# A change to a kernel

A Trainium2 kernel in Tile. Each change is traced through the code before it is run; then its result is given, and at the end why.

## The kernel

This version passes the check below. Parts that the changes do not touch are left out, as marked.

~~~python
import math
from contextlib import ExitStack
import concourse.bass as bass
import concourse.tile as tile
from concourse import mybir
from concourse._compat import with_exitstack
from concourse.masks import make_identity
F32 = mybir.dt.float32
BF16 = mybir.dt.bfloat16
I32 = mybir.dt.int32
AF = mybir.ActivationFunctionType
ALU = mybir.AluOpType
AX = mybir.AxisListType
PSUM = bass.MemoryType.PSUM
DRAM = bass.MemoryType.DRAM
P = 128
GN = 4
GE = 4
AHEAD = 3
TE = 18
UE = 9
EPS = 1e-5
SLOPE = 0.2
TOP_K = 2
CAPACITY_FACTOR = 1.25
@with_exitstack
def gnn_ffn_kernel(ctx: ExitStack, tc: tile.TileContext, x, src, dst, W, att_src, att_dst, bias,
                   g_gamma, g_beta, Wr, br, W1, b1, W2, b2, f_gamma, f_beta, out):
    nc = tc.nc
    N, D = x.shape
# ... lines 31 to 33 left out
    NX, _, F = W1.shape
    KD = D // P
    KF = F // P
    KH = HC // P
    C1 = C + 1
    MW = H * C1
    TW = MW + H
    NT = -(-N // P)
    NA = (NT + 1) * P
    groups = [list(range(t, min(t + GN, NT))) for t in range(0, NT, GN)]
    def rows(t):
        return min(P, N - t * P)
    ctx.enter_context(tc.manual_schedule())
    keep = ctx.enter_context(tc.tile_pool(name="keep", bufs=1))
    dram = ctx.enter_context(tc.tile_pool(name="dram", bufs=1, space=DRAM))
# ... lines 49 to 54 stand in the diff
        full = [t for t in ts if rows(t) == P]
        got = []
        if full:
            a = t2d[full[0] * P:(full[-1] + 1) * P, 0:w]
            got.append((P, 0, len(full), a.rearrange("(c p) d -> p c d", p=P)))
        if len(full) < len(ts):
            t = ts[-1]
            a = t2d[t * P:t * P + rows(t), 0:w]
            got.append((rows(t), len(full), len(ts), a.rearrange("(c p) d -> p c d", c=1)))
        return got
    def spans(ts):
        full = [t for t in ts if rows(t) == P]
        got = [(P, 0, len(full))] if full else []
        if len(full) < len(ts):
            got.append((rows(ts[-1]), len(full), len(ts)))
        return got
    def across(v, n):
        return bass.AP(tensor=v.tensor, offset=v.offset, ap=[[0, P], [1, n]])
    first = ExitStack()
    once = first.enter_context(tc.tile_pool(name="once", bufs=1))
    early = ExitStack()
    pa1 = early.enter_context(tc.tile_pool(name="pa1", bufs=1))
    W_sb = pa1.tile([P, KD, HC], F32, name="W_sb")
    nc.scalar.dma_start(W_sb, W.rearrange("(k p) f -> p k f", p=P))
    att_c = pa1.tile([P, 2, KH], F32, name="att_c")
    for s, att in enumerate((att_src, att_dst)):
        with nc.allow_non_contiguous_dma(reason="one value of each row"):
            nc.scalar.dma_start(att_c[:, s, :], bass.AP(tensor=att.tensor, offset=att.offset,
                                                        ap=[[1, P], [P, KH]]))
    def load_rows(pool, name, of, ts, bufs):
        got = pool.tile([P, GN, D], F32, name=name, bufs=bufs)
        for r, c0, c1, a in node_rows(of, ts, D):
            nc.sync.dma_start(got[:r, c0:c1, :], a)
        return got
    pa = early.enter_context(tc.tile_pool(name="pa", bufs=3))
    xg = {i: load_rows(pa, "xa", x, ts, 5) for i, ts in enumerate(groups[:4])}
# ... lines 91 to 94 left out
    FAR = 2 * N + 2 * P
    drow_i = pa1.tile([P, CE], I32, name="drow_i")
    nc.gpsimd.memset(drow_i, FAR)
    at = 0
# ... lines 99 to 109 left out
    with nc.allow_non_contiguous_dma(reason="one target of each row"):
        for col, at, row0, n in ((0, 0, 0, NC_), (1, CE - 1, 0, NC_ - 1), (1, E - 1, NC_ - 1, 1),
                                 (2, CE, 0, NC_ - 1), (3, CE - 1, 0, NC_ - 1)):
# ... lines 113 to 116 left out
    vec = {}
    for name, v in (("bias", bias), ("gg", g_gamma), ("gb", g_beta), ("fg", f_gamma), ("fb", f_beta)):
        vec[name] = keep.tile([P, D], F32, name=f"v_{name}")
        nc.sync.dma_start(vec[name], across(v, D))
    Wr_sb = keep.tile([P, KD, NX], F32, name="Wr_sb")
# ... lines 122 to 128 left out
    ident = keep.tile([P, P], F32, name="ident")
    make_identity(nc, ident)
# ... lines 131 to 146 left out
    w1s = keep.tile([P, TOP_K, KD, F], F32, name="w1s")
    w2s = keep.tile([P, TOP_K, KF, D], F32, name="w2s")
    b1c = keep.tile([P, KF, TOP_K], F32, name="b1c")
    b2c = keep.tile([P, KD, TOP_K], F32, name="b2c")
    chosen = keep.tile([1, TOP_K + 1, NX], F32, name="chosen")
    def moments(pool, mv, ts, get):
        bn = pool.tile([P, GN, 6], F32, name="bn")
        for j, t in enumerate(ts):
            r = rows(t)
            nc.vector.bn_stats(bn[:r, j, :], get(j, r))
            nc.vector.bn_aggr(mv[:r, j, :], bn[:r, j, :])
    def inverse_std(pool, rstd, mv, ts):
        std = pool.tile([P, GN], F32, name="std")
        for r, c0, c1 in spans(ts):
            nc.scalar.activation(std[:r, c0:c1], mv[:r, c0:c1, 1], AF.Sqrt, bias=eps[:r])
            nc.vector.reciprocal(rstd[:r, c0:c1], std[:r, c0:c1])
    def norm_stats(pool, mv, rstd, ts, get):
        moments(pool, mv, ts, get)
        inverse_std(pool, rstd, mv, ts)
# ... lines 166 to 170 left out
    nc.vector.tensor_scalar(prow, pcol, 1.0, None, op0=ALU.add)
    nc.gpsimd.tensor_copy(t3_all[:, :, 6 * H], prow.to_broadcast([P, NT]))
    psa = early.enter_context(tc.tile_pool(name="psa", bufs=2, space=PSUM))
# ... lines 174 to 179 left out
    for k in range(KH):
        pw = psa.tile([P, 2, D], F32, name="pT")
        for d in range(KD):
            nc.tensor.transpose(pw[:, 0, d * P:(d + 1) * P], W_sb[:, d, k * P:(k + 1) * P], ident)
        nc.vector.tensor_copy(WT[:, k, :], pw[:, 0, :])
    WE = pa1.tile([P, KD, HC + 2 * H], F32, name="WE")
    nc.vector.tensor_copy(WE[:, :, :HC], W_sb)
    for d in range(KD):
        pw = psa.tile([P, 2, D], F32, name="pT")
# ... lines 189 to 195 left out
    def row_stats(q):
        if q >= len(pairs):
            return
        g, ts = q // PG, groups[q // PG]
        if q % PG == 0:
            if g not in xg:
                xg[g] = load_rows(pa, "xa", x, ts, 5)
            stats[g] = (pa.tile([P, GN, 2], F32, name="mv"), pa.tile([P, GN], F32, name="rstd"),
                        pa.tile([P, GN, 6], F32, name="bn"))
        mv, rstd, bn = stats[g]
        for t in pairs[q]:
            r, j = rows(t), t % GN
            nc.vector.bn_stats(bn[:r, j, :], xg[g][:r, j, :])
            nc.vector.bn_aggr(mv[:r, j, :], bn[:r, j, :])
        if pairs[q][-1] == ts[-1]:
            inverse_std(pa, rstd, mv, ts)
    def normed(q):
# ... lines 213 to 215 left out
        mv, rstd, _ = stats[g]
        xns[q] = pa.tile([P, 2, D], F32, name="xn")
        for i, t in enumerate(pairs[q]):
            r, j = rows(t), t % GN
            nc.vector.tensor_scalar(xns[q][:r, i, :], xg[g][:r, j, :], mv[:r, j, 0:1],
                                    rstd[:r, j:j + 1], op0=ALU.subtract, op1=ALU.mult)
        if pairs[q][-1] == groups[g][-1]:
            del stats[g], xg[g]
            if g + 4 < len(groups):
                xg[g + 4] = load_rows(pa, "xa", x, groups[g + 4], 5)
    def transposed(q):
        if q >= len(pairs):
            return
        pT = psa.tile([P, 2, D], F32, name="pT")
        xn = xns.pop(q)
        for i, t in enumerate(pairs[q]):
            r = rows(t)
            for d in range(KD):
                nc.tensor.transpose(pT[:, i, d * P:d * P + r], xn[:r, i, d * P:(d + 1) * P],
                                    ident[:r, :r])
        xTs[q] = pa.tile([P, 2, KD, P], F32, name="xT")
        pv = pT.rearrange("p i (d q) -> p i d q", d=KD)
        for r, c0, c1 in spans(pairs[q]):
            nc.scalar.copy(xTs[q][:, c0:c1, :, :r], pv[:, c0:c1, :, :r])
    def products(q):
        g, ts = q // PG, groups[q // PG]
# ... lines 242 to 245 left out
        xT = xTs.pop(q)
        for i, t in enumerate(pairs[q]):
            r = rows(t)
            for d in range(KD):
                nc.tensor.matmul(ph[:r, i, :HC + 2 * H], xT[:, i, d, :r], WE[:, d, :],
                                 start=(d == 0), stop=(d == KD - 1))
        t0 = pairs[q][0]
        j0 = t0 % GN
        for r, c0, c1 in spans(pairs[q]):
# ... lines 255 to 258 left out
        if pairs[q][-1] == ts[-1]:
            for r, c0, c1 in spans(ts):
# ... lines 261 to 264 left out
            for r, c0, c1, a in node_rows(table, ts, TW):
                nc.sync.dma_start(a, tb[:r, c0:c1, :])
            del tbs[g]
    def target_values(t0, t1):
        n = t1 - t0
        tg = tg_all[:, t0:t1, :]
        z = pa.tile([P, n, H], F32, name="z", bufs=1)
        nc.vector.tensor_copy(tg[:, :, :H], ad_all[:, t0:t1, H:])
        nc.vector.tensor_add(z, ad_all[:, t0:t1, :H], ad_all[:, t0:t1, H:])
        nc.vector.scalar_tensor_tensor(tg[:, :, H:], z, SLOPE, z, op0=ALU.mult, op1=ALU.max)
        left = tg
        for i in range(3):
            part = t3_all[:, t0:t1, 2 * H * i:2 * H * (i + 1)]
            nc.vector.tensor_copy(part, left)
            if i < 2:
                rest = pa.tile([P, n, 2 * H], F32, name=f"rest{i}", bufs=1)
                nc.vector.tensor_sub(rest, left, part)
                left = rest
    def tables(others):
# ... lines 284 to 291 left out
        for q in range(steps):
# ... lines 293 to 296 left out
            next(others, None)
# ... lines 298 to 301 left out
        for _ in others:
            pass
        target_values(done, NT)
    stat = keep.tile([P, NT, 3], F32, name="stat")
    mean = keep.tile([1, D], F32, name="mean")
    sm0 = keep.tile([1, D + 1], F32, name="sm0")
    def node_tiles(pool, ts, *sources):
        a = [pool.tile([P, GN, MW], F32, name=f"a{i}") for i in range(len(sources))]
        for a_s, a_d in zip(a, sources):
            for r, c0, c1, a_r in node_rows(a_d, ts, MW):
                nc.sync.dma_start(a_s[:r, c0:c1, :], a_r)
        xc = pool.tile([P, GN, D + 1], F32, name="xc")
# ... lines 314 to 320 stand in the diff
            av = a0[:r, c0:c1, :].rearrange("p t (h c) -> p t h c", h=H)
            nc.vector.tensor_scalar(den[:r, c0:c1, :], av[:, :, :, C], 1e-16, None, op0=ALU.add)
            nc.vector.reciprocal(den[:r, c0:c1, :], den[:r, c0:c1, :])
        yield
        o = (pool1 or pool).tile([P, GN, D], F32, name="o")
        ob = (pool1 or pool).tile([P, GN, D], F32, name="ob")
        for r, c0, c1 in spans(ts):
            n = c1 - c0
            av = a0[:r, c0:c1, :].rearrange("p t (h c) -> p t h c", h=H)
            nc.vector.tensor_tensor(
                o[:r, c0:c1, :].rearrange("p t (h c) -> p t h c", h=H), av[:, :, :, :C],
                den[:r, c0:c1, :, None].to_broadcast([r, n, H, C]), ALU.mult)
            nc.vector.tensor_add(ob[:r, c0:c1, :], o[:r, c0:c1, :],
                                 vec["bias"][:r, None, :].to_broadcast([r, n, D]))
        yield
        mv = pool.tile([P, GN, 2], F32, name="mvc")
        moments(pool, mv, ts, lambda j, r: ob[:r, j, :])
# ... lines 338 to 340 left out
        inverse_std(pool, rstd, mv, ts)
        for r, c0, c1 in spans(ts):
            nc.vector.scalar_tensor_tensor(off[:r, c0:c1], mv[:r, c0:c1, 0], -1.0,
                                           rstd[:r, c0:c1], op0=ALU.mult, op1=ALU.mult)
        for j, t in enumerate(ts):
            r = rows(t)
            nc.scalar.activation(o[:r, j, :], ob[:r, j, :], AF.Identity, bias=off[:r, j:j + 1],
                                 scale=rstd[:r, j:j + 1])
        yield
        for r, c0, c1 in spans(ts):
            n = c1 - c0
            nc.vector.tensor_mul(ob[:r, c0:c1, :], o[:r, c0:c1, :],
                                 vec["gg"][:r, None, :].to_broadcast([r, n, D]))
            nc.vector.tensor_add(o[:r, c0:c1, :], ob[:r, c0:c1, :],
                                 vec["gb"][:r, None, :].to_broadcast([r, n, D]))
        yield
        mv2 = pool.tile([P, GN, 2], F32, name="mv2")
        for r, c0, c1 in spans(ts):
            nc.vector.scalar_tensor_tensor(
                xc[:r, c0:c1, :D], o[:r, c0:c1, :], 0.0, xc[:r, c0:c1, :D],
                op0=ALU.max, op1=ALU.add)
        moments(pool, mv2, ts, lambda j, r: xc[:r, j, :D])
        yield
        rstd2 = pool.tile([P, GN], F32, name="rstd2")
        inverse_std(pool, rstd2, mv2, ts)
        for r, c0, c1 in spans(ts):
            nc.vector.tensor_copy(stat[:r, t0 + c0:t0 + c1, 0], mv2[:r, c0:c1, 0])
            nc.vector.tensor_copy(stat[:r, t0 + c0:t0 + c1, 1], rstd2[:r, c0:c1])
            nc.vector.tensor_copy(xc[:r, c0:c1, D], mv2[:r, c0:c1, 0])
            nc.vector.scalar_tensor_tensor(stat[:r, t0 + c0:t0 + c1, 2], mv2[:r, c0:c1, 0], -1.0,
# ... lines 371 to 380 stand in the diff
        for d in range(KD):
            nc.tensor.matmul(p[:, d:d + 1], m[:, d * P:(d + 1) * P], ones_r[:, 0:1],
                             start=True, stop=True)
        yield
        mean_c = pool.tile([P, KD], F32, name=f"mean_c{name}")
        nc.vector.tensor_copy(mean_c, p[:, :KD])
        yield
        p_lg = p[:1, KD:KD + NX]
        for d in range(KD):
            nc.tensor.matmul(p_lg, mean_c[:, d:d + 1], Wr_sb[:, d, :],
                             start=(d == 0), stop=(d == KD - 1))
# ... lines 392 to 395 left out
    def best(pool, v, oh, name):
        vj = v[:, None, :].to_broadcast([1, NX, NX])
        ve = v[:, :, None].to_broadcast([1, NX, NX])
        gt, same, tied, ahead = (pool.tile([1, NX, NX], F32, name=f"{n}{name}")
                                 for n in ("gt", "same", "tied", "ahead"))
# ... lines 401 to 403 left out
        nc.vector.tensor_add(ahead, gt, tied)
        yield
        rank = pool.tile([1, NX], F32, name=f"rank{name}")
        nc.vector.tensor_reduce(rank, ahead, AX.X, ALU.add)
# ... lines 408 to 411 left out
    wrow_d = dram.tile([NT, CT], BF16, name="wrow_d")
    jrow = once.tile([P, P], F32, name="jrow")
    in_order = once.tile([1, 1], I32, name="in_order")
    pq = early.enter_context(tc.tile_pool(name="pq", bufs=1))
    psq = early.enter_context(tc.tile_pool(name="psq", bufs=1, space=PSUM))
    def stretches():
# ... lines 418 to 422 left out
        nc.vector.tensor_scalar(jrow, i_pj, prow, None, op0=ALU.add)
# ... lines 424 to 432 left out
        nc.vector.tensor_scalar(tcol, pcol, float(P), None, op0=ALU.mult)
# ... lines 434 to 443 left out
        nc.vector.tensor_reduce(bound, under, AX.X, ALU.add)
        nc.vector.tensor_scalar(bound, bound, float(P), None, op0=ALU.mult)
# ... lines 446 to 450 left out
        nc.vector.tensor_reduce(n_less, less, AX.X, ALU.add)
        yield
        here = pq.tile([P, NT], F32, name="here")
        nc.vector.tensor_scalar(here, first_f, bound, n_less, op0=ALU.is_equal, op1=ALU.mult)
# ... lines 455 to 457 left out
        nc.vector.scalar_tensor_tensor(here, past, float(CE), here, op0=ALU.mult, op1=ALU.max)
# ... lines 459 to 483 left out
        nc.vector.tensor_reduce(bad[:, 2:3], down[:, 1:], AX.X, ALU.add)
# ... lines 485 to 498 left out
        nc.vector.tensor_reduce(n_bad, many, AX.X, ALU.add)
# ... lines 500 to 508 left out
        for k0 in range(0, TE, 4):
            n = min(4, TE - k0)
            p_t = psq.tile([P, 4, P], F32, name="p_t")
            for k in range(n):
                nc.tensor.transpose(p_t[:, k, :NT], srow[:NT, (k0 + k) * P:(k0 + k + 1) * P],
                                    ident[:NT, :NT])
# ... lines 515 to 518 left out
    ewc = keep.tile([P, 3 * TOP_K], F32, name="ewc")
    hit = keep.tile([1, 1], I32, name="hit")
    def route(pool, p0):
        def row(name, *shape):
            return pool.tile([1, *shape], F32, name=f"r_{name}", bufs=1)
        lg = yield from logits(p0, pool, mean, "")
        def softmax(v, name):
            mx, sh, ex, sm, rc, res = (row(f"{name}{i}", n)
                                       for i, n in enumerate((1, NX, NX, 1, 1, NX)))
# ... lines 528 to 532 left out
            nc.vector.tensor_reduce(sm, ex, AX.X, ALU.add)
            nc.vector.reciprocal(rc, sm)
            nc.vector.tensor_scalar(res, ex, rc, None, op0=ALU.mult)
            return res
        rw = yield from softmax(lg, "sa")
        capacity = float(math.ceil(N * CAPACITY_FACTOR / NX))
        load = row("load", NX)
        nc.vector.tensor_scalar(load, rw, float(N), 1e-30, op0=ALU.mult, op1=ALU.max)
# ... lines 541 to 543 left out
        nc.vector.tensor_scalar(sc, il, capacity, 1.0, op0=ALU.mult, op1=ALU.min)
# ... lines 545 to 554 left out
        nc.vector.tensor_reduce(ew[:, :2 * TOP_K], prod, AX.X, ALU.add)
# ... lines 556 to 560 left out
        nc.vector.tensor_scalar(dn, ed, 1.0, None, op0=ALU.add)
# ... lines 562 to 564 left out
        nc.vector.tensor_scalar(wd, oh[:, 0, :], ew[:, 2:3], None, op0=ALU.mult)
        nc.vector.scalar_tensor_tensor(oh[:, 2, :], oh[:, 1, :], ew[:, 3:4], wd,
                                       op0=ALU.mult, op1=ALU.add)
# ... lines 568 to 575 left out
        nc.vector.tensor_reduce(right, lk, AX.X, ALU.add)
        nc.vector.tensor_copy(ew[:, 2 * TOP_K:], right[:, :TOP_K])
        nc.vector.tensor_scalar(hit, right[:, TOP_K:], float(TOP_K), None, op0=ALU.is_equal)
        yield
        p_ew = p0[:, 16:16 + 3 * TOP_K]
        nc.tensor.matmul(p_ew, ones_r, ew, start=True, stop=True)
        yield
        nc.vector.tensor_copy(ewc, p_ew)
    def by_tiles():
        AH = 2
        UW = UE * (6 * H + 1)
        units = [(t, k0) for t in range(NT) for k0 in range(0, TE, UE)]
# ... lines 588 to 600 stand in the diff
                got[u] = pwg.tile([P, UE, TW], F32, name="rows_w")
                for k in range(UE):
                    nc.gpsimd.indirect_dma_start(
                        out=got[u][:, k, :], out_offset=None, in_=table,
                        in_offset=bass.IndirectOffsetOnAxis(ap=src_c[:, k0 + k, t:t + 1], axis=0))
            def tile_rows(t):
                if t < NT:
                    wb[t] = pw.tile([P, CT], BF16, name="wb")
                    nc.sync.dma_start(wb[t], wrow_d[t:t + 1, :].to_broadcast([P, CT]))
            def across_rows(u):
                t, k0 = u
                ohT[u] = pw.tile([P, UE * P], BF16, name="ohT", bufs=3)
# ... lines 613 to 625 left out
            def weights(u):
                rs = got[u]
                av = ad[u][:, :UW].rearrange("p (k v) -> p k v", k=UE)
                adv = pw.tile([P, UE, 2 * H], F32, name="adv")
                nc.vector.tensor_reduce(
                    adv, av[:, :, :6 * H].rearrange("p k (s v) -> p k v s", s=3), AX.X, ALU.add)
# ... lines 632 to 634 left out
                nc.vector.scalar_tensor_tensor(z2, z, SLOPE, z, op0=ALU.mult, op1=ALU.max)
# ... lines 636 to 639 left out
            def edge_rows(u):
                av = ad[u][:, :UW].rearrange("p (k v) -> p k v", k=UE)
                oh[u] = pw.tile([P, UE, P], F32, name="oh")
                nc.vector.tensor_tensor(oh[u], jrow[:, None, :].to_broadcast([P, UE, P]),
                                        av[:, :, 6 * H:].to_broadcast([P, UE, P]), ALU.is_equal)
            def messages(u):
                ms[u] = pw.tile([P, UE, MW], F32, name="ms")
                w = ad.pop(u)[:, UW:].rearrange("p (k h) -> p k h", h=H)
                nc.vector.tensor_tensor(
                    ms[u].rearrange("p t (h c) -> p t h c", h=H),
                    got.pop(u)[:, :, :MW].rearrange("p t (h c) -> p t h c", h=H),
                    w[:, :, :, None].to_broadcast([P, UE, H, C1]), ALU.mult)
            def sums(u):
                t, k0 = u
                if k0 == 0:
                    po[t] = psw.tile([P, MW], F32, name="po_w")
                m, e = ms.pop(u), oh.pop(u)
                for k in range(UE):
                    nc.tensor.matmul(po[t], e[:, k, :], m[:, k, :], start=(k0 + k == 0),
                                     stop=(k0 + k == TE - 1))
            def node_sums(t):
                j, r = t % GN, rows(t)
# ... lines 662 to 668 stand in the diff
                lg = yield from logits(p, pe, mean0, "_l")
                yield
                yield from best(pe, lg, guess, "_l")
                yield
                prod = pe.tile([1, TOP_K, NX], F32, name="prod_l")
                for k in range(TOP_K):
                    nc.vector.tensor_mul(prod[:, k, :], guess[:, k, :], number)
                which = pe.tile([1, TOP_K], F32, name="which")
                nc.vector.tensor_reduce(which, prod, AX.X, ALU.add)
                which_i = pe.tile([1, TOP_K], I32, name="which_i")
# ... lines 679 to 681 left out
                for k in range(TOP_K):
# ... lines 683 to 686 left out
                    with nc.allow_non_contiguous_dma(reason="one row of biases"):
# ... lines 688 to 690 left out
            def experts(g):
                ts = groups[g]
                xe = load_rows(pe, "xe", x1, ts, 1)
                yield
                for j, t in enumerate(ts):
                    r = rows(t)
                    nc.scalar.activation(xe[:r, j, :], xe[:r, j, :], AF.Identity,
                                         bias=stat[:r, t, 2:3], scale=stat[:r, t, 1:2])
                yield
                n = sum(rows(t) for t in ts)
                pT = []
                for d in range(KD):
                    pT.append(psh.tile([P, GN * P], F32, name="ph_e"))
                    for j, t in enumerate(ts):
                        r = rows(t)
                        nc.tensor.transpose(pT[d][:, j * P:j * P + r],
                                            xe[:r, j, d * P:(d + 1) * P], ident[:r, :r])
                yield
                xT = pe.tile([P, KD, GN * P], F32, name="xT_e", bufs=2)
                for d in range(KD):
                    nc.scalar.copy(xT[:, d, :n], pT[d][:, :n])
                hT = pe.tile([P, TOP_K * KF, GN * P], F32, name="hT_e")
                ph = {}
                def hidden(m):
                    k, c = divmod(m, KF)
                    ph[m] = psh.tile([P, GN * P], F32, name="ph_e")
                    for d in range(KD):
                        nc.tensor.matmul(ph[m][:, :n], w1s[:, k, d, c * P:(c + 1) * P],
                                         xT[:, d, :n], start=(d == 0), stop=(d == KD - 1))
                def gelu(m):
                    k, c = divmod(m, KF)
                    nc.scalar.activation(hT[:, m, :n], ph.pop(m)[:, :n], AF.Gelu,
# ... lines 723 to 729 left out
                for k in range(TOP_K):
                    y = pe.tile([P, KD, GN * P], F32, name=f"y{k}_e")
                    for d in range(KD):
# ... lines 733 to 738 left out
                        nc.vector.scalar_tensor_tensor(y[:, d, :n], py[:, :n], b2c[:, d, k:k + 1],
                                                       xT[:, d, :n], op0=ALU.add, op1=ALU.add)
                    nc.sync.dma_start(both_rows(k, ts), y[:, :, :n])
            def further(chains):
                return [c for c in chains if next(c, chains) is None]
# ... lines 744 to 751 left out
            running, with_nodes, sought = [], {}, None
            EG = 7
            begun, free_at = 0, 0
            def forward(n):
                nonlocal running, sought, begun, free_at
                running = further(running)
                for g in [g for g, c in with_nodes.items() if c not in running]:
                    del with_nodes[g]
                    if g == 0:
                        sought = likely()
                        running.append(sought)
                if (sought is not None and sought not in running and free_at <= n <= U - 12
                        and begun < len(groups) and begun not in waiting
                        and begun not in with_nodes):
                    running.append(experts(begun))
                    begun, free_at = begun + 1, n + EG
            waiting = set(range(len(groups)))
            for n in range(U + 2):
                if n + AH < U:
                    gather(units[n + AH])
                if n < U:
                    t, k0 = units[n]
                    if k0 == 0 and t % GN == 0:
                        group[t // GN] = node_tiles(pcw, groups[t // GN], table)
# ... lines 776 to 779 left out
                    edge_rows(units[n])
                if n + 2 < U:
                    across_rows(units[n + 2])
                if n < U:
                    messages(units[n])
                if 1 <= n <= U:
                    sums(units[n - 1])
                if n > 1 and units[n - 2][1] + UE >= TE:
                    t = units[n - 2][0]
                    node_sums(t)
# ... lines 790 to 806 stand in the diff
                forward(n)
# ... lines 808 to 818 stand in the diff
                while chains or g < len(groups):
                    if g < len(groups) and n % EG == 0:
                        chains.append(experts(g))
                        g += 1
                    chains = further(chains)
                    n += 1
                    yield
            was_hit = nc.values_load(hit, min_val=0, max_val=1)
            with tc.If(was_hit != 0) as cmp:
                weighted_sums(pe, take, psm, ahead, others())
            with cmp.Else():
                general(pe, take, psh, psm)
    def by_scatter():
        with tc.tile_pool(name="pb1", bufs=1) as pb1, tc.tile_pool(name="pbg", bufs=AHEAD + 2) as pbg, \
                tc.tile_pool(name="pb", bufs=2) as pb, \
                tc.tile_pool(name="pss", bufs=2, space=PSUM) as pss, \
                tc.tile_pool(name="pso", bufs=4, space=PSUM) as pso:
            for ts in groups:
                for r, c0, c1, a in node_rows(target, ts, 2 * H):
# ... lines 838 to 845 left out
            nc.scalar.dma_start(acc[0][N:N + P, :], zero[:, :MW])
            for ts in groups:
                tc0 = pb.tile([P, GN, MW], F32, name="tc0")
                for (r, c0, c1, a), (_, _, _, a_o) in zip(node_rows(table, ts, MW),
                                                          node_rows(acc[0], ts, MW)):
                    nc.scalar.dma_start(tc0[:r, c0:c1, :], a)
                    nc.scalar.dma_start(a_o, tc0[:r, c0:c1, :])
            before = pb1.tile([P, P], F32, name="before")
            nc.vector.tensor_scalar(before, i_pj, 0.0, None, op0=ALU.is_lt)
            spare = pb1.tile([P, 1], F32, name="spare")
            nc.vector.tensor_scalar(spare, pcol, float(N), None, op0=ALU.add)
# ... lines 857 to 868 left out
            for r, c0, c1 in ((P, 0, TM), (ET, TM, TA)):
                if r and c1 > c0:
                    nc.vector.tensor_copy(dst_f[:r, c0:c1], dst_i[:r, c0:c1])
                    nc.vector.tensor_scalar(to_spare[:r, c0:c1], dst_f[:r, c0:c1], -1.0, spare[:r],
                                            op0=ALU.mult, op1=ALU.add)
            egroups = [(P, list(range(t, min(t + GE, TM)))) for t in range(0, TM, GE)]
            if ET:
                egroups.append((ET, [TM]))
            got = {}
            def gather(g, k):
# ... lines 879 to 881 left out
                if k == 0:
                    got[g] = (pbg.tile([P, GE, TW], F32, name="rows_s"),
                              pbg.tile([P, GE, 2 * H], F32, name="rows_t"))
                for to, table_, idx in ((got[g][0], table, src_i), (got[g][1], target, dst_i)):
                    nc.gpsimd.indirect_dma_start(
                        out=to[:r, k, :], out_offset=None, in_=table_,
                        in_offset=bass.IndirectOffsetOnAxis(ap=idx[:r, ts[k]:ts[k] + 1], axis=0))
            eq, where = {}, {}
            def equal_targets(g):
                r, ts = egroups[g]
                n, t0 = len(ts), ts[0]
                ps = pss.tile([P, GE, P], F32, name="ps")
                for k, t in enumerate(ts):
                    nc.tensor.transpose(ps[:, k, :r], dst_f[:r, t:t + 1].to_broadcast([r, P]),
                                        ident[:r, :r])
                eq[g] = pb.tile([P, GE, P], F32, name="eq", bufs=3)
                nc.vector.tensor_tensor(eq[g][:r, :n, :r], ps[:r, :n, :r],
                                        dst_f[:r, t0:t0 + n, None].to_broadcast([r, n, r]),
                                        ALU.is_equal)
                eb = pb.tile([P, GE, P], F32, name="eb")
                nc.vector.tensor_tensor(eb[:r, :n, :r], eq[g][:r, :n, :r],
                                        before[:r, None, :r].to_broadcast([r, n, r]), ALU.mult)
                cnt = pb.tile([P, GE], F32, name="cnt")
                nc.vector.tensor_reduce(cnt[:r, :n], eb[:r, :n, :r], AX.X, ALU.add)
                off = pb.tile([P, GE], F32, name="off")
                nc.vector.scalar_tensor_tensor(off[:r, :n], cnt[:r, :n], 0.0,
                                               to_spare[:r, t0:t0 + n], op0=ALU.is_gt, op1=ALU.mult)
                where[g] = pb.tile([P, GE], I32, name="where", bufs=3)
                nc.vector.tensor_tensor(where[g][:r, :n], off[:r, :n], dst_f[:r, t0:t0 + n], ALU.add)
            sums = {}
            def messages(g):
                r, ts = egroups[g]
                n = len(ts)
                rs, rt = got.pop(g)
# ... lines 916 to 918 left out
                nc.vector.scalar_tensor_tensor(z2[:r, :n], z[:r, :n], SLOPE, z[:r, :n],
                                               op0=ALU.mult, op1=ALU.max)
# ... lines 921 to 925 left out
                nc.vector.tensor_tensor(
                    ms[:r, :n].rearrange("p t (h c) -> p t h c", h=H),
                    rs[:r, :n, :MW].rearrange("p t (h c) -> p t h c", h=H),
                    pe[:r, :n, :, None].to_broadcast([r, n, H, C1]), ALU.mult)
                sums[g] = pb.tile([P, GE, MW], F32, name="sums", bufs=3)
                e = eq.pop(g)
# ... lines 932 to 935 left out
            def scatter(g, k):
# ... lines 937 to 939 left out
                nc.gpsimd.indirect_dma_start(
                    out=acc[ts[k] % 2],
                    out_offset=bass.IndirectOffsetOnAxis(ap=where[g][:r, k:k + 1], axis=0),
                    in_=sums[g][:r, k, :], in_offset=None, compute_op=ALU.add)
# ... lines 944 to 950 left out
                    equal_targets(g + 1)
                for k in range(GE):
                    if g + AHEAD < len(egroups):
                        gather(g + AHEAD, k)
                    scatter(g, k)
                del sums[g], where[g]
        with tc.tile_pool(name="pgc", bufs=2) as pgc, \
                tc.tile_pool(name="psg", bufs=1, space=PSUM) as psc:
            pm = psc.tile([1, D + 1], F32, name="pm")
            for ts in groups:
# ... lines 961 to 967 stand in the diff
            row_mean(mean, sm, N)
            for _ in route(pgc, psc.tile([P, D], F32, name="p_r")):
# ... lines 970 to 979 stand in the diff
        def take(kind):
            taken[kind] += 1
            return whole[:, kind, taken[kind] % SLOTS]
        return take
    def fill(to, of, ts):
        for r, c0, c1, a in node_rows(of, ts, D):
            nc.sync.dma_start(to[:r, c0:c1, :], a)
        return to
    def both_rows(k, ts):
# ... lines 989 to 995 stand in the diff
        ohc = pr.tile([NX, TOP_K + 1], F32, name="ohc")
        nc.vector.tensor_copy(ohc, p_oh[:NX, 0, :TOP_K + 1])
        wdc = pr.tile([NX, P], F32, name="wdc")
        nc.vector.tensor_copy(wdc, ohc[:, TOP_K:].to_broadcast([NX, P]))
        nc.tensor.matmul(p_oh[:, 1, :D], wdc, b2_sb, start=True, stop=True)
        b2w = pr.tile([P, D], F32, name="b2w")
        nc.vector.tensor_copy(b2w, p_oh[:, 1, :D])
        for w_s, w_d, kn in ((w1s, W1, KD), (w2s, W2, KF)):
            flat = w_d.rearrange("e r c -> (e r) c")
            for k in range(TOP_K):
                at = pr.tile([P, 1], F32, name="at")
                nc.vector.scalar_tensor_tensor(at, ewc[:, k:k + 1], float(kn * P), pcol,
                                               op0=ALU.mult, op1=ALU.add)
                for c in range(kn):
                    ix = pr.tile([P, 1], I32, name="ix")
                    nc.vector.tensor_scalar(ix, at, float(c * P), None, op0=ALU.add)
                    nc.gpsimd.indirect_dma_start(
                        out=w_s[:, k, c, :], out_offset=None, in_=flat,
                        in_offset=bass.IndirectOffsetOnAxis(ap=ix, axis=0))
# ... lines 1015 to 1021 stand in the diff
        nc.vector.tensor_copy(b1c, p_b1[:, 0, :KF * TOP_K].rearrange("p (c k) -> p c k", k=TOP_K))
        ready = {}
        def tokens(i):
            ts = groups[i]
            xd = fill(take(2), x1, ts)
            xf = take(0)
            for j, t in enumerate(ts):
                r = rows(t)
# ... lines 1030 to 1043 stand in the diff
                                     b2w[:r, None, :].to_broadcast([r, c1 - c0, D]))
            ready[i] = (xd, xT, xb, n)
        tokens(0)
        for i, ts in enumerate(groups):
            xd, xT, xb, n = ready.pop(i)
            hT = [take(1).rearrange("p (m a) c -> p m (a c)", m=2)
                  for _ in range(TOP_K * KF // 2)]
            for k in range(TOP_K):
                for c in range(KF):
                    m = k * KF + c
                    ph = psh.tile([P, GN * P], F32, name="ph_e")
                    for d in range(KD):
                        nc.tensor.matmul(ph[:, :n], w1s[:, k, d, c * P:(c + 1) * P], xT[:, d, :n],
                                         start=(d == 0), stop=(d == KD - 1))
                    nc.scalar.activation(hT[m // 2][:, m % 2, :n], ph[:, :n], AF.Gelu,
                                         bias=b1c[:, c, k:k + 1])
            if i + 1 < len(groups):
                tokens(i + 1)
            y = take(0)
            for j, t in enumerate(ts):
                r = rows(t)
# ... lines 1065 to 1069 left out
                nc.vector.tensor_add(y[:r, j, :], py[:r, :D], xb[:r, j, :])
            mv = pr.tile([P, GN, 2], F32, name="mvg")
            rstd = pr.tile([P, GN], F32, name="rstdg")
            norm_stats(pr, mv, rstd, ts, lambda j, r: y[:r, j, :])
            yn = take(0)
            for j, t in enumerate(ts):
                r = rows(t)
                nc.vector.tensor_scalar(yn[:r, j, :], y[:r, j, :], mv[:r, j, 0:1],
                                        rstd[:r, j:j + 1], op0=ALU.subtract, op1=ALU.mult)
            for r, c0, c1 in spans(ts):
                m = c1 - c0
                nc.gpsimd.tensor_mul(y[:r, c0:c1, :], yn[:r, c0:c1, :],
                                     vec["fg"][:r, None, :].to_broadcast([r, m, D]))
                nc.vector.tensor_add(yn[:r, c0:c1, :], y[:r, c0:c1, :],
                                     vec["fb"][:r, None, :].to_broadcast([r, m, D]))
                nc.vector.tensor_add(yn[:r, c0:c1, :], yn[:r, c0:c1, :], xd[:r, c0:c1, :])
            for r, c0, c1, a in node_rows(out, ts, D):
                nc.sync.dma_start(a, yn[:r, c0:c1, :])
    def final_loads(take, i):
        if i >= len(groups):
            return None
        ts = groups[i]
        n = sum(rows(t) for t in ts)
# ... lines 1093 to 1135 stand in the diff
                nc.vector.scalar_tensor_tensor(off[:r, c0:c1], mv[:r, c0:c1, 0], -1.0,
# ... lines 1137 to 1152 stand in the diff
        weighed(0)
        transposed(0)
        weighed(1)
        statistics(0)
        transposed(1)
        for i in range(NG):
            normed(i)
            weighed(i + 2)
# ... lines 1161 to 1172 stand in the diff
    with cmp.Else():
        by_scatter()
    first.close()
_INS = ['x', 'src', 'dst', 'L0_gnn_W', 'L0_gnn_att_src', 'L0_gnn_att_dst', 'L0_gnn_bias',
        'L0_gnn_ln_gamma', 'L0_gnn_ln_beta', 'L0_ffn_Wr', 'L0_ffn_br', 'L0_ffn_W1', 'L0_ffn_b1',
        'L0_ffn_W2', 'L0_ffn_b2', 'L0_ffn_gamma', 'L0_ffn_beta']
def kernel(**inputs):
    import numpy as _np
    import concourse.bacc as _bacc
    import concourse.tile as _tile
    from concourse import mybir as _mybir
# ... lines 1184 to 1186 left out
    for name in _INS:
        a = _np.ascontiguousarray(inputs[name])
        arrays[f"in_{name}_dram"] = a
        args.append(nc.dram_tensor(f"in_{name}_dram", a.shape, _mybir.dt.from_np(a.dtype), kind="ExternalInput").ap())
    shape = arrays["in_x_dram"].shape
    args.append(nc.dram_tensor("out_0_dram", shape, _mybir.dt.float32, kind="ExternalOutput").ap())
# ... lines 1193 to 1196 left out
~~~

## The check

Each version is built for the chip and then run in the instruction-level simulator with its race detector on. The run must end, and the outputs must be finite and agree with the reference within bounds. A version can fail by a data race, a semaphore race, a deadlock, NaN or inf, wrong values, a read of memory that it has not written, or a refusal by the build. The simulator fills memory that was never written with NaN and refuses most reads of bytes that still belong to an earlier tile. Tile gives a tile its slot at its first write; tiles of one tag take their slots in the order in which the code first writes them, while other ready work may be reordered; a deadlock over slots is found when the kernel is built. The race detector takes semaphore waits and drains, with what follows from them, as order. Queue order serves between TensorE's matmuls and transposes, except in the row-tile case below; on another engine it does not order a compute instruction's write after an earlier compute instruction's read, whatever the distance. It also counts as data races, when nothing orders them, two engines on one PSUM bank and 32-partition quadrant, reads included; two matmuls from different row tiles of one tiling mode into one bank and quadrant; and two Pool instructions in which different Q7 cores both read or both write the same 16 partitions, the cores being counted from each operand's start partition. A wait on an engine's compute instruction covers its earlier compute instructions. Most reads of SBUF or PSUM bytes last written under another tensor's name are refused, padding included.

## Change 1, to the kernel above

~~~diff
--- before.py
+++ after.py
@@ -49,6 +49,7 @@
     table = dram.tile([N, TW], F32, name="table")
     target = dram.tile([N, 2 * H], F32, name="target")
     x1 = dram.tile([N, D], F32, name="x1")
+    x1b = dram.tile([N, D], F32, name="x1b")
     acc = [dram.tile([NA, MW], F32, name=f"acc{i}") for i in range(2)]
     both = [dram.tile([D, N], F32, name=f"both{i}") for i in range(2)]
     def node_rows(t2d, ts, w):
@@ -314,7 +315,7 @@
         for r, c0, c1, a_r in node_rows(x, ts, D):
             nc.sync.dma_start(xc[:r, c0:c1, :D], a_r)
         return *a, xc
-    def nodes(pool, pm, a0, xc, ts, apart=0, pool1=None):
+    def nodes(pool, pm, a0, xc, ts, parts=((0, NT),), pool1=None):
         t0 = ts[0]
         den = pool.tile([P, GN, H], F32, name="den")
         for r, c0, c1 in spans(ts):
@@ -371,10 +372,18 @@
                                            rstd2[:r, c0:c1], op0=ALU.mult, op1=ALU.mult)
         for j, t in enumerate(ts):
             r = rows(t)
-            nc.tensor.matmul(pm, stat[:r, t, 1:2], xc[:r, j, :], start=(t in (0, apart)),
-                             stop=(t in (apart - 1, NT - 1)))
+            nc.tensor.matmul(pm[-1], stat[:r, t, 1:2], xc[:r, j, :],
+                             start=any(t == a for a, _ in parts),
+                             stop=any(t == b - 1 for _, b in parts))
         for r, c0, c1, a in node_rows(x1, ts, D):
             nc.sync.dma_start(a, xc[:r, c0:c1, :D])
+        yield
+        xb = (pool1 or pool).tile([P, GN, D], F32, name="xb")
+        for r, c0, c1 in spans(ts):
+            nc.vector.tensor_add(xb[:r, c0:c1, :], xc[:r, c0:c1, :D],
+                                 vec["fb"][:r, None, :].to_broadcast([r, c1 - c0, D]))
+        for r, c0, c1, a in node_rows(x1b, ts, D):
+            nc.sync.dma_start(a, xb[:r, c0:c1, :])
     def row_mean(to, sm, n):
         nc.vector.tensor_scalar(to, sm[:, :D], sm[:, D:], 1.0 / n, op0=ALU.subtract, op1=ALU.mult)
     def logits(p, pool, m, name):
@@ -588,13 +597,16 @@
         with tc.tile_pool(name="pe", bufs=1) as pe, \
                 tc.tile_pool(name="pcw", bufs=2) as pcw, tc.tile_pool(name="pco", bufs=1) as pco, \
                 tc.tile_pool(name="psh", bufs=3, space=PSUM) as psh, \
-                tc.tile_pool(name="psc", bufs=1, space=PSUM) as psc, ExitStack() as st:
+                ExitStack() as st:
             of_edges = ExitStack()
+            psc = of_edges.enter_context(tc.tile_pool(name="psc", bufs=1, space=PSUM))
             pw = of_edges.enter_context(tc.tile_pool(name="pw", bufs=2))
             pwg = of_edges.enter_context(tc.tile_pool(name="pwg", bufs=AH + 2))
             psa2 = of_edges.enter_context(tc.tile_pool(name="psa2", bufs=2, space=PSUM))
             psw = of_edges.enter_context(tc.tile_pool(name="psw", bufs=2, space=PSUM))
-            pm = psc.tile([1, D + 1], F32, name="pm")
+            pm = [psc.tile([1, D + 1], F32, name="pm")]
+            LATE = groups[-2][0]
+            parts = ((0, GN), (GN, LATE), (LATE, NT))
             got, wb, ohT, oh, ad, ms, po, group = {}, {}, {}, {}, {}, {}, {}, {}
             def gather(u):
                 t, k0 = u
@@ -662,7 +674,7 @@
                 a0 = group[t // GN][0]
                 nc.vector.tensor_add(a0[:r, j, :], po.pop(t)[:r], a0[:r, j, :])
             def likely():
-                nc.vector.tensor_copy(sm0, pm)
+                nc.vector.tensor_copy(sm0, pm[-1])
                 mean0 = pe.tile([1, D], F32, name="mean0")
                 row_mean(mean0, sm0, GN * P)
                 p = psh.tile([P, GN * P], F32, name="ph_e")
@@ -790,17 +802,19 @@
                     g = t // GN
                     if t == groups[g][-1]:
                         a0, xc = group.pop(g)
-                        with_nodes[g] = nodes(pcw, pm, a0, xc, groups[g], GN, pco)
+                        with_nodes[g] = nodes(pcw, pm, a0, xc, groups[g], parts, pco)
                         running.append(with_nodes[g])
                         waiting.discard(g)
                 forward(n)
+            assert all(groups[g][0] >= LATE for g in with_nodes)
+            sm = pe.tile([1, D + 1], F32, name="sm")
+            nc.vector.tensor_add(sm, sm0, pm[-1])
             of_edges.close()
             pf = st.enter_context(tc.tile_pool(name="pf", bufs=1))
             take = slots(pf)
-            psm = st.enter_context(tc.tile_pool(name="psm", bufs=2, space=PSUM))
-            ahead = [final_loads(take, i) for i in range(SLOTS - 1)]
-            for i in range(BETA):
-                with_beta(ahead[i], groups[i])
+            psm = st.enter_context(tc.tile_pool(name="psm", bufs=5, space=PSUM))
+            ahead = [final_loads(take, i) for i in range(SLOTS)]
+            pm.append(psm.tile([P, 2, D], F32, name="mix").rearrange("p a c -> p (a c)")[:1, :D + 1])
             n = U + 2
             while running:
                 running.sort(key=lambda c: c not in with_nodes.values())
@@ -808,11 +822,10 @@
                 n += 1
             warm = pe.tile([P, 1], F32, name="warm")
             nc.scalar.activation(warm, ones_c, AF.Exp)
-            sm = pe.tile([1, D + 1], F32, name="sm")
-            nc.vector.tensor_add(sm, sm0, pm)
+            nc.vector.tensor_add(sm, sm, pm[-1])
             row_mean(mean, sm, N)
-            p_r = psm.tile([P, 2, 512], F32, name="mix")
-            for _ in route(pe, p_r[:, 0, :]):
+            p_r = psm.tile([P, 2, D], F32, name="mix")
+            for _ in route(pe, p_r.rearrange("p a c -> p (a c)")):
                 pass
             def others():
                 chains, g, n = [], begun, 0
@@ -961,7 +974,7 @@
                 a0, a1, xc = node_tiles(pgc, ts, *acc)
                 for r, c0, c1 in spans(ts):
                     nc.vector.tensor_add(a0[:r, c0:c1, :], a0[:r, c0:c1, :], a1[:r, c0:c1, :])
-                for _ in nodes(pgc, pm, a0, xc, ts):
+                for _ in nodes(pgc, [pm], a0, xc, ts):
                     pass
             sm = pgc.tile([1, D + 1], F32, name="sm")
             nc.vector.tensor_copy(sm, pm)
@@ -970,10 +983,10 @@
                 pass
         with tc.tile_pool(name="pg1", bufs=1) as pg1, tc.tile_pool(name="pgf", bufs=1) as pgf, \
                 tc.tile_pool(name="psgh", bufs=3, space=PSUM) as psgh, \
-                tc.tile_pool(name="psgm", bufs=2, space=PSUM) as psgm:
+                tc.tile_pool(name="psgm", bufs=5, space=PSUM) as psgm:
             general(pg1, slots(pgf), psgh, psgm)
     SLOTS = 7
-    BETA = 4
+    MIXED = 16
     def slots(pool):
         whole = pool.tile([P, 3, SLOTS, GN, D], F32, name="whole")
         taken = [0, 0, 0]
@@ -989,7 +1002,7 @@
         c0 = ts[0] * P
         return both[k].rearrange("(d p) n -> p d n", p=P)[:, :, c0:c0 + sum(rows(t) for t in ts)]
     def general(pr, take, psh, psm):
-        p_oh = psm.tile([P, 2, 512], F32, name="mix")
+        p_oh = psm.tile([P, 2, D], F32, name="mix")
         for k in range(TOP_K + 1):
             nc.tensor.matmul(p_oh[:NX, 0, k:k + 1], chosen[:, k, :], ones_r[:, 0:1],
                              start=True, stop=True)
@@ -1015,7 +1028,7 @@
         for k in range(TOP_K):
             nc.vector.tensor_scalar(w2s[:, k], w2s[:, k], ewc[:, TOP_K + k:TOP_K + k + 1],
                                     None, op0=ALU.mult)
-        p_b1 = psm.tile([P, 2, 512], F32, name="mix")
+        p_b1 = psm.tile([P, 2, D], F32, name="mix")
         for c in range(KF):
             nc.tensor.matmul(p_b1[:, 0, c * TOP_K:(c + 1) * TOP_K], b1_sb[:, c * P:(c + 1) * P],
                              ohc[:, :TOP_K], start=True, stop=True)
@@ -1030,14 +1043,14 @@
                 nc.vector.tensor_scalar(xf[:r, j, :], xd[:r, j, :], stat[:r, t, 0:1],
                                         stat[:r, t, 1:2], op0=ALU.subtract, op1=ALU.mult)
             xT = take(0).rearrange("p (d a) c -> p d (a c)", d=KD)
-            pT = psm.tile([P, KD, GN * P], F32, name="mix")
             n = sum(rows(t) for t in ts)
             for d in range(KD):
+                pT = psm.tile([P, 2, D], F32, name="mix").rearrange("p a c -> p (a c)")
                 for j, t in enumerate(ts):
                     r = rows(t)
-                    nc.tensor.transpose(pT[:, d, j * P:j * P + r], xf[:r, j, d * P:(d + 1) * P],
+                    nc.tensor.transpose(pT[:, j * P:j * P + r], xf[:r, j, d * P:(d + 1) * P],
                                         ident[:r, :r])
-                nc.vector.tensor_copy(xT[:, d, :n], pT[:, d, :n])
+                nc.vector.tensor_copy(xT[:, d, :n], pT[:, :n])
             xb = take(1)
             for r, c0, c1 in spans(ts):
                 nc.gpsimd.tensor_add(xb[:r, c0:c1, :], xf[:r, c0:c1, :],
@@ -1093,43 +1106,47 @@
         got = [take(k) for k in range(TOP_K)]
         for k in range(TOP_K):
             nc.sync.dma_start(wide(got[k])[:, :, :n], both_rows(k, ts))
-        return *got, fill(take(TOP_K), x1, ts)
+        return *got, fill(take(TOP_K), x1b, ts)
     def wide(piece):
         return piece.rearrange("p (d a) c -> p d (a c)", d=KD)
-    def with_beta(got, ts):
-        for r, c0, c1 in spans(ts):
-            nc.gpsimd.tensor_add(got[2][:r, c0:c1, :], got[2][:r, c0:c1, :],
-                                 vec["fb"][:r, None, :].to_broadcast([r, c1 - c0, D]))
     def weighted_sums(pe, take, psm, ahead, others):
         NG = len(groups)
         held = dict(enumerate(ahead))
         ps, mvs = {}, {}
+        by = pe.tile([P, TOP_K, P], F32, name="by")
+        for k in range(TOP_K):
+            nc.vector.tensor_scalar(by[:, k, :], ident, ewc[:, 2 * TOP_K + k:2 * TOP_K + k + 1],
+                                    None, op0=ALU.mult)
         def weighed(i):
-            if i >= NG:
-                return
-            n = sum(rows(t) for t in groups[i])
-            u, v = (wide(piece)[:, :, :n] for piece in held[i][:2])
-            w0 = ewc[:, 2 * TOP_K:2 * TOP_K + 1]
-            nc.scalar.mul(u, u, w0)
-            nc.vector.scalar_tensor_tensor(v, v, ewc[:, 2 * TOP_K + 1:], u,
-                                           op0=ALU.mult, op1=ALU.add)
+            if i < MIXED:
+                n = sum(rows(t) for t in groups[i])
+                u, v = (wide(piece)[:, :, :n] for piece in held[i][:2])
+                nc.scalar.mul(u, u, ewc[:, 2 * TOP_K:2 * TOP_K + 1])
+                nc.vector.scalar_tensor_tensor(v, v, ewc[:, 2 * TOP_K + 1:], u,
+                                               op0=ALU.mult, op1=ALU.add)
         def transposed(i):
             if i >= NG:
                 return
-            v = wide(held[i][1])
-            ps[i] = psm.tile([P, GN, D], F32, name="mix")
+            u, v = (wide(piece) for piece in held[i][:2])
+            ps[i] = [psm.tile([P, 2, D], F32, name="mix") for _ in range(0, len(groups[i]), 2)]
             for j, t in enumerate(groups[i]):
                 r = rows(t)
                 for d in range(KD):
-                    nc.tensor.transpose(ps[i][:r, j, d * P:(d + 1) * P], v[:, d, j * P:j * P + r],
-                                        ident)
+                    to = ps[i][j // 2][:r, j % 2, d * P:(d + 1) * P]
+                    c = slice(j * P, j * P + r)
+                    if i < MIXED:
+                        nc.tensor.transpose(to, v[:, d, c], ident)
+                    else:
+                        for k, of in enumerate((u, v)):
+                            nc.tensor.matmul(to, of[:, d, c], by[:, k, :], start=(k == 0),
+                                             stop=(k == TOP_K - 1))
         def statistics(i):
             if i >= NG:
                 return
             mvs[i] = pe.tile([P, GN, 2], F32, name="mvf", bufs=3)
-            moments(pe, mvs[i], groups[i], lambda j, r: ps[i][:r, j, :])
+            moments(pe, mvs[i], groups[i], lambda j, r: ps[i][j // 2][:r, j % 2, :])
         def normed(i):
-            s, p, mv = held[i][0], ps.pop(i), mvs.pop(i)
+            p, mv = ps[i], mvs.pop(i)
             rstd, off = (pe.tile([P, GN], F32, name=name, bufs=3) for name in ("rstdf", "offf"))
             inverse_std(pe, rstd, mv, groups[i])
             for r, c0, c1 in spans(groups[i]):
@@ -1137,16 +1154,16 @@
                                                rstd[:r, c0:c1], op0=ALU.mult, op1=ALU.mult)
             for j, t in enumerate(groups[i]):
                 r = rows(t)
-                nc.scalar.activation(s[:r, j, :], p[:r, j, :], AF.Identity,
+                nc.scalar.activation(p[j // 2][:r, j % 2, :], p[j // 2][:r, j % 2, :], AF.Identity,
                                      bias=off[:r, j:j + 1], scale=rstd[:r, j:j + 1])
+        def stored(i):
+            s, _, xb = held.pop(i)
+            p = ps.pop(i)
             for r, c0, c1 in spans(groups[i]):
-                nc.gpsimd.tensor_mul(s[:r, c0:c1, :], s[:r, c0:c1, :],
-                                     vec["fg"][:r, None, :].to_broadcast([r, c1 - c0, D]))
-        def stored(i):
-            if i < 0:
-                return
-            s, _, xb = held.pop(i)
-            for r, c0, c1 in spans(groups[i]):
+                for c in range(c0, c1, 2):
+                    e = min(c + 2, c1)
+                    nc.vector.tensor_mul(s[:r, c:e, :], p[c // 2][:r, c % 2:c % 2 + e - c, :],
+                                         vec["fg"][:r, None, :].to_broadcast([r, e - c, D]))
                 nc.vector.tensor_add(s[:r, c0:c1, :], s[:r, c0:c1, :], xb[:r, c0:c1, :])
             for r, c0, c1, a in node_rows(out, groups[i], D):
                 nc.sync.dma_start(a, s[:r, c0:c1, :])
@@ -1161,12 +1178,10 @@
             next(others, None)
             statistics(i + 1)
             transposed(i + 2)
-            next(others, None)
-            stored(i - 1)
-            if i + BETA < NG:
-                with_beta(held[i + BETA], groups[i + BETA])
-            held[i + SLOTS - 1] = final_loads(take, i + SLOTS - 1)
-        stored(NG - 1)
+            if i % 2:
+                next(others, None)
+            stored(i)
+            held[i + SLOTS] = final_loads(take, i + SLOTS)
     ordered = nc.values_load(in_order, min_val=0, max_val=1)
     with tc.If(ordered != 0) as cmp:
         by_tiles()
~~~

### Trace

1. Hunks in order.
- `x1b` DRAM tile [N, D].
- `nodes`: `apart` becomes `parts`; `pm` becomes a list, read as `pm[-1]`; start and stop come from `parts`; a new `yield`, then tile `xb` and a store to `x1b`.
- `by_tiles`: `psc` moves into `of_edges`; `pm` is a one-item list; `LATE` and three parts.
- `likely` reads `pm[-1]`.
- After the loop: an assert, `sm = sm0 + pm[-1]`, `of_edges.close()`, `psm` with 5 slots, `ahead` of 7, and a second `pm` in a "mix" tile.
- `sm` is added to again; `p_r` becomes [P, 2, D].
- `by_scatter` passes `[pm]`; `psgm` has 5 slots; `MIXED` replaces `BETA`.
- `general`: "mix" shapes shrink, with one `pT` per d.
- Final stage: x1b loads, `with_beta` removed, `by`, weighted matmuls for i >= 16, ACT in place in PSUM, and `stored(i)` on VectorE.

2. PSUM space. The old `pT` [P, KD, GN*P] shared tag "mix" with [P, GN, D] and [P, 2, 512]. `pT` flattened to 2*D must serve `pT[:, j*P + r]` up to 512 columns, so D = 256 and KD = 2. [P, 2, 256] F32 is 2048 bytes, one bank. Edge phase: psh 3 + psc 1 + psa2 2 + psw 2 = 8. Final phase: psh 3 + psm 5 = 8. `by_scatter` tail: psgh 3 + psgm 5 = 8, after `psg` closes. Each fits exactly. The second `pm` takes [:1, :257] of a 512-column bank, legal.

3. The first `pm` is freed by `of_edges.close()`. Its last read is `nc.vector.tensor_add(sm, sm0, pm[-1])`, placed before the close. `sm0` is written by `likely` from the part (0, GN). Part (GN, LATE) restarts at t = 4, after `likely` copied the first part; Tile orders that WAR as it did with `apart`.

4. Do the late groups write the second `pm`? Chain steps in `nodes`: the visible yields before the matmul follow the denominators, `ob`, the activations, the `gb` add and the second moments, which makes five. Lines 338 to 340 are left out; they must create `rstd` and `off`, and the third line may be a yield as in the `rstd2` twin. The matmul then lies in step 7 (step 6 without it), and `xb` in step 8. Each tile has TE/UE = 2 units. With s tiles in the last group, the second-last chain is appended at n = U + 1 - 2s and stepped in the same iteration by `forward(n)`, so it takes 2s + 1 steps by n = U + 1. With s = 1 or 2 that is 3 or 5 steps: its matmul comes after `pm.append`, so `start` at t = LATE opens the new bank. With s = 3 it is 7 and with s = 4 it is 9: the matmul would go into the old bank with start=True, dropping (GN, LATE), and the last group would then accumulate in a bank never started. The assert only excludes earlier groups that are still running; it does not exclude this.

5. N is not printed, so s is open. The choice of `groups[-2]` rather than the last group is what s <= 2 needs, since both chains are then truly unfinished at the close. The group before has 2s + 9 >= 11 steps against 8, so it is finished and its matmuls have gone to the old bank. The assert agrees. This remains the main condition on a pass.

6. `xb` and the lifetime of `xc`. Group g is appended at n = 8g + 9; step 8 falls at n = 8g + 16, the iteration in which `node_tiles` of g + 2 wants an `xc` slot (bufs=2), written earlier in the same iteration. Could this deadlock? Of step 8 the release needs only the VectorE add of group g, which reads `xc` and `vec["fb"]` and writes the single `xb`; that slot needs only the store of g - 1, issued earlier. The add does not need group g + 2's load, so no data cycle exists. The left-out lines of that iteration could only add queue order. Under `tc.manual_schedule()` ready work is not reordered.

7. "mix" slots in the final loop. `pm` and `p_r` are done by then. `transposed(0)` and `transposed(1)` hold 4 slots. At i = 0, `transposed(2)` takes the fifth for its first tile; the second needs a tile of ps0, last read in `stored(0)`, which is written later in the code. Is it circular? `stored(0)` reads `ps[0]` after `normed(0)`, `vec["fg"]` and the x1b load; nothing there reads ps2. At i = 1 an expert step stands between `transposed(3)` and `stored(1)`, so a strictly program-ordered PE and DVE could block one another. By data, neither expert work nor `stored(1)` depends on ps3. This is a second risk.

8. Operands. `activation(p, p)` reads and writes F32 PSUM on ScalarE, which the Trainium skill's PSUM page allows for 4-byte dtypes. `tensor_mul` has one PSUM input and one SBUF input. GpSimd lost its muls and adds here, so no PSUM operand reaches it. `to` for weighted matmuls is [r, 128]: stationary `of[:, d, c]` is [P, r], moving `by[:, k, :]` is [P, P], giving the transpose scaled by w_k. The sum over k is the former blend.

9. Accumulation groups in one bank: regions (j % 2, d) each run k = 0 then k = 1 before the next region opens. A later `first_mm` clears bits of finished regions only, not their data. The tensors are summed correctly.

10. Does `stored` index properly? spans start at 0 or len(full). If len(full) is odd, a ragged span starts at odd c: c % 2 = 1 and e = c + 1 since that span has one tile. For a full span, c starts at 0, so slices never cross a tile. Closed by `c % 2:c % 2 + e - c`.

11. Slots of `whole`: seven groups held; `held[i + SLOTS]` is taken after `stored(i)`, in the same ring position. Weights for i + 2 read other positions. `y` loads from `both` for late groups: the last experts run through `others` before their loads as before, but loads are now requested one position later in the ring (i + 7 after `stored(i)`, against i + 6 before) and `others` gets one call fewer on even i. Initial loads cover groups 0 to 6, begun during the edges. DRAM writes must precede the reads in code: about U/7 groups have begun by U - 12, leaving one or two for `others`. The left-out middle lines of `experts` make a step count impossible.

12. x1b contents: x1 + beta for every row, from the `xb` step run to exhaustion by `while running`; `by_scatter` drains `nodes` too. `general` still uses x1 and adds `fb` itself. Consistent.

13. SBUF growth: `xb` is 4 KiB in `pco` and, with bufs=2, 8 KiB in `pgc`; `by` is 1 KiB in `pe`. The total cannot be formed from the printed lines.

14. Weighing. The riskiest access is the late matmul into `pm[-1]`, sound if the second-last chain has not reached step 7; `LATE = groups[-2][0]` fits that. If it has, part (GN, LATE) is dropped, as in step 4. The slot order of step 7 ranks second. All other accesses close. The forecast leans narrowly to a pass.

Verdict before the run: it passes the check (chance of passing: 54 in 100).

### Result

The version passed the check. It also gave the right result on a Trainium2 chip.

## Why change 1 passed

A near version deadlocked:

~~~text
DeadlockException: Deadlock detected!
Tile ob_17516 (needed by I-17518, InstTensorTensor from kernel.py::334) is waiting for a slot of tag 'ob' (without tag= or offset=, a tile's tag is its name) of pool 'pco' (bufs=1); all of that tag's slots are held by ob_17396.
If the tiles on a line above must be live at the same time, raise bufs= for their tag or give some of them another tag.
  line 1207, in kernel: with _tile.TileContext(nc) as tc:
~~~

From that version to this one:

~~~diff
--- before.py
+++ after.py
@@ -379,9 +379,10 @@
             nc.sync.dma_start(a, xc[:r, c0:c1, :D])
         yield
+        xb = (pool1 or pool).tile([P, GN, D], F32, name="xb")
         for r, c0, c1 in spans(ts):
-            nc.vector.tensor_add(ob[:r, c0:c1, :], xc[:r, c0:c1, :D],
+            nc.vector.tensor_add(xb[:r, c0:c1, :], xc[:r, c0:c1, :D],
                                  vec["fb"][:r, None, :].to_broadcast([r, c1 - c0, D]))
         for r, c0, c1, a in node_rows(x1b, ts, D):
-            nc.sync.dma_start(a, ob[:r, c0:c1, :])
+            nc.sync.dma_start(a, xb[:r, c0:c1, :])
     def row_mean(to, sm, n):
         nc.vector.tensor_scalar(to, sm[:, :D], sm[:, D:], 1.0 / n, op0=ALU.subtract, op1=ALU.mult)
~~~

The place most easily broken is the new last step of `nodes`. `pco` has bufs=1, and in code order the chains of the last two groups overlap when the last group is short. Each tile's life in that pool must therefore end before the next chain's first write of the tag.

With `xb = (pool1 or pool).tile([P, GN, D], F32, name="xb")`, the first write, the add and the store to `x1b` all stand in one step. The earlier chain runs that step before the later one reaches it. `ob` keeps its shorter life, ending at the `vec["gb"]` add.

The near version wrote the beta sum into `ob` after the extra `yield`. That stretched each chain's `ob` to its last step. The message shows ob_17516, needed by I-17518, waiting while ob_17396 holds the only slot. Likely these belong to the last and second-last groups. The later group's first write then stands in the code ahead of the add and store that end ob_17396's life, probably on the same VectorE order. The message gives the slot shortage; the code gives the overlap if the last group has at most two tiles, which the printed lines do not show. During the edges, groups start eight iterations apart and eight steps just fit, so only the short last group exposes this.

The trace in hindsight. The forecast was right. Step 6 decided it: "that slot needs only the store of g - 1, issued earlier" is what separates `xb` from a stretched `ob`. One figure is false: step 11's "about U/7 groups have begun by U - 12". With two units a tile and four tiles a group there are only about U/8 groups in all, and no expert chain starts before `likely` has finished, so the "one or two" left for `others` does not follow from it.

With s tiles in the last group, its step 2 follows step 2s + 2 of the chain before. An overlap with that chain's step 8 needs s at most 2, so, if the message names those two groups, the near run supports the condition left open in steps 4 and 5.

Step 4 rests on left-out lines for its step count, step 11 on a guess about `others`. `tc.manual_schedule()` keeps every engine in the written order, so no reordering could rescue the near version's slot wait. The pass settles the `mix` slots for this build, without showing why.

To carry over. When a generator gains a late step that reuses a tile from a bufs=1 pool, count whether the next generator's first write of that tag comes earlier in the code, especially for a short last group. A separate tag written and read within one step avoided it here.
